# A change to a kernel

A Trainium2 kernel in Tile for eight cores. Each change is traced through the code before it is run; then its result is given, and at the end why.

## The inputs

From the reference program:

~~~python
kernel_name = 'mk_flamingo_gated_d1_seqx_r4_00dab9'
~~~

The reference program's inputs, by name, type and shape, before any split over the cores:

~~~text
x: bfloat16 [4, 512, 512]
ctx_512: bfloat16 [4, 512, 128]
g_xattn: bfloat16 [1]
g_ffn: bfloat16 [1]
L0_xattn_Wq: bfloat16 [512, 512]
L0_xattn_Wkv_expand: bfloat16 [1024, 128]
L0_xattn_Wout: bfloat16 [512, 512]
L0_ffn_w_gating: bfloat16 [2, 512, 2048]
L0_ffn_w_linear: bfloat16 [2048, 512]
~~~

## The kernel

This version passes the check below.

~~~python
import numpy as np
import ml_dtypes
import concourse.tile as tile
import concourse.bass as bass
from concourse import mybir
from concourse.masks import make_identity
from concourse.libnrt import ArmIdentity
from concourse.kernels.custom_comms.operand import get_peer_info
ALL = ("core_a", "core_b", "hbm")
BF = mybir.dt.bfloat16
F32 = mybir.dt.float32
U16 = mybir.dt.uint16
I32 = mybir.dt.int32
ALU = mybir.AluOpType
ACT = mybir.ActivationFunctionType
POOL = mybir.EngineType.Pool
SCALE = float(1.0 / np.sqrt(np.float32(32.0)))
EPS = 1e-5
def input_shard_spec():
    return {
        "x": (("core_a", "core_b"), None, None),
        "ctx_512": (("core_a", "core_b"), None, None),
        "L0_ffn_w_gating": (None, None, ALL),
        "L0_ffn_w_linear": (ALL, None),
    }
def quant_bf16(nc, eng, tmp, out, in_, n):
    t = tmp.tile([128, n], U16, name="qt")
    m = tmp.tile([128, n], BF, name="qm")
    r = tmp.tile([128, n], BF, name="qr")
    nc.vector.tensor_scalar(out=t[:], in0=in_.bitcast(U16), scalar1=0x7F80, scalar2=0x40,
                            op0=ALU.bitwise_and, op1=ALU.bitwise_or)
    nc.vector.tensor_scalar(out=m[:], in0=t[:].bitcast(BF), scalar1=1.5 * 2.0 ** -6, scalar2=16.0,
                            op0=ALU.max, op1=ALU.mult)
    eng.tensor_tensor(out=r[:], in0=in_, in1=m[:], op=ALU.add)
    eng.tensor_tensor(out=out, in0=r[:], in1=m[:], op=ALU.subtract)
def kernel(tc, ins, outs):
    nc = tc.nc
    x, ctx = ins["x"], ins["ctx_512"]
    wq, wkv, wout = ins["L0_xattn_Wq"], ins["L0_xattn_Wkv_expand"], ins["L0_xattn_Wout"]
    wg, wl = ins["L0_ffn_w_gating"], ins["L0_ffn_w_linear"]
    gx, gf = ins["g_xattn"], ins["g_ffn"]
    out = outs[0]
    groups = [list(range(8))]
    pid = nc.sync.partition_id()
    par = nc.sync.snap(pid % 2) if hasattr(nc.sync, "snap") else pid % 2
    tri = (np.arange(128)[:, None] <= (2 * np.arange(64)[None, :] + np.arange(2)[:, None, None]))
    mask_d = nc.inline_tensor(tri.astype(ml_dtypes.bfloat16), name="mask_tri")
    with (
        tc.sbuf_pool(name="const", bufs=1) as const,
        tc.sbuf_pool(name="work", bufs=2) as work,
        tc.sbuf_pool(name="qtmp", bufs=2) as qtmp,
    ):
        wg_sb = const.tile([128, 2, 4, 256], BF, name="wg_sb")
        for g in range(2):
            nc.scalar.dma_start(out=wg_sb[:, g], in_=wg[g].rearrange("(k p) f -> p k f", p=128))
        wl_sb = const.tile([128, 2, 512], BF, name="wl_sb")
        x_sb = const.tile([128, 2, 512], BF, name="x_sb")
        xv = x[0].rearrange("(b p two) d -> p b two d", p=128, two=2)
        nc.sync.dma_start(out=x_sb[:], in_=xv[:, :, bass.ds(par, 1), :].rearrange("p b o d -> p b (o d)"))
        wq_sb = const.tile([128, 4, 512], BF, name="wq_sb")
        nc.sync.dma_start(out=wq_sb[:], in_=wq.rearrange("(k p) f -> p k f", p=128))
        ctx_sb = const.tile([128, 4, 128], BF, name="ctx_sb")
        nc.sync.dma_start(out=ctx_sb[:], in_=ctx[0].rearrange("(k p) f -> p k f", p=128))
        wkv_sb = const.tile([128, 8, 128], BF, name="wkv_sb")
        nc.sync.dma_start(out=wkv_sb[:], in_=wkv.rearrange("(k p) f -> p k f", p=128))
        nc.scalar.dma_start(out=wl_sb[:], in_=wl.rearrange("(k p) f -> p k f", p=128))
        wout_sb = const.tile([128, 4, 512], BF, name="wout_sb")
        nc.scalar.dma_start(out=wout_sb[:], in_=wout.rearrange("(k p) f -> p k f", p=128))
        mask = const.tile([128, 64], BF, name="mask")
        nc.sync.dma_start(out=mask[:], in_=mask_d[bass.ds(par, 1)].rearrange("o p c -> p (o c)"))
        g_sb = const.tile([128, 2], BF, name="g_sb")
        nc.sync.dma_start(out=g_sb[:, 0:1], in_=gx.rearrange("(o a) -> o a", o=1).to_broadcast((128, 1)))
        nc.sync.dma_start(out=g_sb[:, 1:2], in_=gf.rearrange("(o a) -> o a", o=1).to_broadcast((128, 1)))
        th = const.tile([128, 2], F32, name="th")
        nc.scalar.activation(out=th[:], in_=g_sb[:], func=ACT.Tanh)
        ident = const.tile([128, 128], BF, name="ident")
        make_identity(nc, ident[:])
        neghalf = const.tile([128, 1], F32, name="neghalf")
        nc.gpsimd.memset(neghalf[:], -0.5)
        wgq = [const.tile([128, 2, 4, 128], BF, name=f"wgq{h}") for h in range(2)]
        wlq = const.tile([128, 1024], BF, name="wlq")
        wga = [const.tile([128, 8, 1024], BF, name=f"wga{h}") for h in range(2)]
        wla = const.tile([128, 8, 1024], BF, name="wla")
        for h in range(2):
            for g in range(2):
                quant_bf16(nc, nc.vector, qtmp, wgq[h][:, g].rearrange("p k f -> p (k f)"),
                           wg_sb[:, g, :, h * 128:(h + 1) * 128], 512) if False else None
        for h in range(2):
            wc = const.tile([128, 2, 4, 128], BF, name=f"wc{h}")
            nc.gpsimd.tensor_copy(out=wc[:], in_=wg_sb[:, :, :, h * 128:(h + 1) * 128])
            quant_bf16(nc, nc.vector, qtmp, wgq[h][:].rearrange("p g k f -> p (g k f)"),
                       wc[:].rearrange("p g k f -> p (g k f)"), 1024)
        quant_bf16(nc, nc.vector, qtmp, wlq[:], wl_sb[:].rearrange("p k f -> p (k f)"), 1024)
        with tc.collective(replica_groups=groups, shared_outs=[wga[0][:], wga[1][:], wla[:]], sems=3) as cc:
            srcs = [wgq[0][:].rearrange("p g k f -> p (g k f)"), wgq[1][:].rearrange("p g k f -> p (g k f)"), wlq[:]]
            dsts = [wga[0], wga[1], wla]
            incs = []
            for i in range(3):
                incs.append(cc.remote_dma_broadcast_einops(dsts[i][:], srcs[i], remote_sem=cc.sems[i],
                                                           repeat="R p f -> S p R f"))
            for i in range(3):
                cc.wait_inc(cc.sems[i], incs[i], acquire=[dsts[i][:]])
        with (
            tc.psum_pool(name="ps_t", bufs=2) as ps_t,
            tc.psum_pool(name="ps_a", bufs=2) as ps_a,
            tc.psum_pool(name="ps_s", bufs=2) as ps_s,
        ):
            def transpose_to(dst, srcs):
                pt = ps_t.tile([128, 512], BF, name="pt")
                for i, s in enumerate(srcs):
                    nc.tensor.transpose(pt[:, i * 128:(i + 1) * 128], s, ident[:])
                nc.any.tensor_copy(out=dst, in_=pt[:, :128 * len(srcs)])
            def layernorm_stats(src, name):
                st = work.tile([128, 6], F32, name=name + "st")
                mv = work.tile([128, 2], F32, name=name + "mv")
                ve = work.tile([128, 1], F32, name=name + "ve")
                rstd = work.tile([128, 1], F32, name=name + "rs")
                nc.vector.bn_stats(out=st[:], in_=src)
                nc.vector.bn_aggr(out=mv[:], in_=st[:])
                nc.vector.tensor_scalar(out=ve[:], in0=mv[:, 1:2], scalar1=EPS, scalar2=None, op0=ALU.add)
                nc.gpsimd.tensor_tensor(out=rstd[:], in0=ve[:], in1=neghalf[:], op=ALU.pow)
                return mv[:, 0:1], rstd[:]
            xnT = const.tile([128, 4, 256], BF, name="xnT")
            for b in range(2):
                mean, rstd = layernorm_stats(x_sb[:, b, :], "l1")
                xn = work.tile([128, 512], BF, name="xn")
                nc.vector.tensor_scalar(out=xn[:], in0=x_sb[:, b, :], scalar1=mean, scalar2=rstd,
                                        op0=ALU.subtract, op1=ALU.mult)
                transpose_to(xnT[:, :, b * 128:(b + 1) * 128],
                             [xn[:, i * 128:(i + 1) * 128] for i in range(4)])
            wqT = const.tile([128, 4, 512], BF, name="wqT")
            for i in range(4):
                transpose_to(wqT[:, i, :], [wq_sb[:, o, i * 128:(i + 1) * 128] for o in range(4)])
            ctxT = const.tile([128, 512], BF, name="ctxT")
            transpose_to(ctxT[:], [ctx_sb[:, k, :] for k in range(4)])
            wkvT = const.tile([128, 1024], BF, name="wkvT")
            for i in range(2):
                transpose_to(wkvT[:, i * 512:(i + 1) * 512], [wkv_sb[:, 4 * i + k, :] for k in range(4)])
            woutT = const.tile([128, 4, 512], BF, name="woutT")
            for i in range(4):
                transpose_to(woutT[:, i, :], [wout_sb[:, o, i * 128:(i + 1) * 128] for o in range(4)])
            kT = const.tile([128, 4, 512], BF, name="kT")
            qpad = const.tile([128, 4, 4, 256], BF, name="qpad")
            nc.gpsimd.memset(qpad[:], 0.0)
            v1 = const.tile([128, 4, 16, 33], BF, name="v1")
            nc.gpsimd.memset(v1[:], 1.0)
            P = const.tile([128, 16, 768], BF, name="P")
            for lo in (256, 640):
                nc.gpsimd.memset(P[:, :, lo:lo + 64], 0.0)
            for k in range(4):
                pv = ps_a.tile([128, 512], F32, name="pa")
                nc.tensor.matmul(pv[:], lhsT=ctxT[:, k * 128:(k + 1) * 128], rhs=wkvT[:, 512:1024], start=True, stop=True)
                nc.any.tensor_copy(out=v1[:, k, :, 0:32], in_=pv[:].rearrange("p (h d) -> p h d", d=32))
            for g in range(4):
                pk = ps_a.tile([128, 512], F32, name="pa")
                nc.tensor.matmul(pk[:], lhsT=wkvT[:, g * 128:(g + 1) * 128], rhs=ctxT[:], start=True, stop=True)
                nc.any.tensor_copy(out=kT[:, g, :], in_=pk[:])
                pq = ps_a.tile([128, 512], F32, name="pa")
                for i in range(4):
                    nc.tensor.matmul(pq[:, :256], lhsT=wqT[:, i, g * 128:(g + 1) * 128], rhs=xnT[:, i, :],
                                     start=(i == 0), stop=(i == 3))
                for h in range(4):
                    nc.any.tensor_copy(out=qpad[32 * h:32 * h + 32, g, h, :], in_=pq[32 * h:32 * h + 32, :256])
            KB = [(0, 0, 256), (320, 64, 192), (512, 128, 128), (704, 192, 64)]
            for g in range(4):
                for h in range(4):
                    hh = 4 * g + h
                    s = ps_s.tile([128, 1024], F32, name="s")
                    pos = [0, 256, 512, 640]
                    for kb in range(4):
                        _, q0, n = KB[kb]
                        nc.tensor.matmul(s[:, pos[kb]:pos[kb] + n], lhsT=kT[:, g, kb * 128:(kb + 1) * 128],
                                         rhs=qpad[:, g, h, q0:256], start=True, stop=True)
                    for kb in range(4):
                        dst, q0, n = KB[kb]
                        nc.scalar.activation(out=P[:, hh, dst:dst + n], in_=s[:, pos[kb]:pos[kb] + n],
                                             func=ACT.Exp, scale=SCALE)
                for kb in range(4):
                    dst = KB[kb][0]
                    nc.vector.tensor_tensor(out=P[:, 4 * g:4 * g + 4, dst:dst + 64],
                                            in0=P[:, 4 * g:4 * g + 4, dst:dst + 64],
                                            in1=mask[:].unsqueeze(1).to_broadcast((128, 4, 64)), op=ALU.mult)
            attnT = const.tile([128, 4, 256], BF, name="attnT")
            x1 = const.tile([128, 2, 512], F32, name="x1")
            xqT = const.tile([128, 4, 256], BF, name="xqT")
            BLK = [[0, 256], [128, 384, 512, 640]]
            for b in range(2):
                at = work.tile([128, 16, 32], BF, name="at")
                for half in range(2):
                    po = ps_a.tile([128, 512], F32, name="pa")
                    pov = po[:, :264].rearrange("p (h c) -> p h c", c=33)
                    for h8 in range(8):
                        hh = half * 8 + h8
                        n = len(BLK[b])
                        for j, off in enumerate(BLK[b]):
                            nc.tensor.matmul(pov[:, h8, :], lhsT=P[:, hh, off:off + 128], rhs=v1[:, j, hh, :],
                                             start=(j == 0), stop=(j == n - 1))
                    rec = work.tile([128, 8, 1], F32, name="rec")
                    nc.vector.reciprocal(out=rec[:], in_=pov[:, :, 32:33])
                    nc.vector.tensor_tensor(out=at[:, half * 8:half * 8 + 8, :], in0=pov[:, :, 0:32],
                                            in1=rec[:].to_broadcast((128, 8, 32)), op=ALU.mult)
                atf = at[:].rearrange("p h d -> p (h d)")
                transpose_to(attnT[:, :, b * 128:(b + 1) * 128], [atf[:, i * 128:(i + 1) * 128] for i in range(4)])
                pa = ps_a.tile([128, 512], F32, name="pa")
                for i in range(4):
                    nc.tensor.matmul(pa[:], lhsT=attnT[:, i, b * 128:(b + 1) * 128], rhs=woutT[:, i, :],
                                     start=(i == 0), stop=(i == 3))
                nc.vector.scalar_tensor_tensor(out=x1[:, b, :], in0=pa[:], scalar=th[:, 0:1], in1=x_sb[:, b, :],
                                               op0=ALU.mult, op1=ALU.add)
                mean, rstd = layernorm_stats(x1[:, b, :], "l2")
                xn = work.tile([128, 512], F32, name="xn2")
                nc.vector.tensor_scalar(out=xn[:], in0=x1[:, b, :], scalar1=mean, scalar2=rstd,
                                        op0=ALU.subtract, op1=ALU.mult)
                t = work.tile([128, 512], I32, name="x2t")
                nc.vector.tensor_scalar(out=t[:], in0=xn[:].bitcast(I32), scalar1=0x7F800000, scalar2=0x00400000,
                                        op0=ALU.bitwise_and, op1=ALU.bitwise_or)
                m = work.tile([128, 512], F32, name="x2m")
                nc.vector.tensor_scalar(out=m[:], in0=t[:].bitcast(F32), scalar1=1.5 * 2.0 ** -6, scalar2=2.0 ** 20,
                                        op0=ALU.max, op1=ALU.mult)
                r = work.tile([128, 512], F32, name="x2r")
                nc.vector.tensor_tensor(out=r[:], in0=xn[:], in1=m[:], op=ALU.add)
                xq = work.tile([128, 512], BF, name="xq")
                nc.vector.tensor_tensor(out=xq[:], in0=r[:], in1=m[:], op=ALU.subtract)
                transpose_to(xqT[:, :, b * 128:(b + 1) * 128], [xq[:, i * 128:(i + 1) * 128] for i in range(4)])
        recv = const.tile([128, 4, 2, 2, 512], BF, name="recv")
        nc.gpsimd.memset(recv[:], 0.0)
        aq = const.tile([128, 16, 256], BF, name="aq")
        o_sb = [const.tile([128, 512], BF, name=f"o{b}") for b in range(2)]
        with (
            tc.psum_pool(name="ps_g", bufs=4) as ps_g,
            tc.psum_pool(name="ps_y", bufs=1) as ps_y,
        ):
            for c in range(16):
                h, r = c // 8, c % 8
                w = wga[h][:, r, :].rearrange("p (g k f) -> p g k f", g=2, k=4)
                pg = ps_g.tile([128, 2, 256], F32, name="pg")
                for g in range(2):
                    for k in range(4):
                        nc.tensor.matmul(pg[:, g, :], lhsT=w[:, g, k, :], rhs=xqT[:, k, :],
                                         start=(k == 0), stop=(k == 3))
                ge = work.tile([128, 256], BF, name="ge")
                nc.scalar.activation(out=ge[:], in_=pg[:, 0, :], func=ACT.Gelu_apprx_tanh)
                a = work.tile([128, 256], BF, name="a")
                nc.vector.tensor_tensor(out=a[:], in0=pg[:, 1, :], in1=ge[:], op=ALU.mult)
                quant_bf16(nc, nc.vector, qtmp, aq[:, c, :], a[:], 256)
            for b in range(2):
                py = ps_y.tile([128, 512], F32, name=f"py{b}")
                for c in range(16):
                    h, r = c // 8, c % 8
                    nc.tensor.matmul(py[:], lhsT=aq[:, c, b * 128:(b + 1) * 128],
                                     rhs=wla[:, r, h * 512:(h + 1) * 512], start=(c == 0), stop=(c == 15))
                nc.vector.scalar_tensor_tensor(out=o_sb[b][:], in0=py[:], scalar=th[:, 1:2], in1=x1[:, b, :],
                                               op0=ALU.mult, op1=ALU.add)
        outv = out.rearrange("b (k p two) d -> p b k two d", p=128, two=2)
        with tc.collective(replica_groups=groups, shared_outs=[recv[:]], sems=2) as cc:
            for b in range(2):
                for arm in tc.SwitchCoreId([POOL], n=128):
                    rank = arm.logical % 8
                    dst = next(a for a in map(lambda k: ArmIdentity(k, n=128), range(128))
                               if a.logical == arm.logical - rank)
                    if rank == 0:
                        cc.wait_entry_barrier(synchronizes=[recv[:]])
                        total = 0
                        for k in range(128):
                            a = ArmIdentity(k, n=128)
                            if a.logical // 8 == arm.logical // 8 and a.logical != arm.logical:
                                total += get_peer_info(a.pa, arm.pa).peer_dma_mask.bit_count()
                        cc.wait_inc(cc.sems[b], total, acquire=[recv[:, :, b]])
                    else:
                        info = get_peer_info(arm.pa, dst.pa)
                        cc.remote_dma(recv[:, rank // 2, b, rank % 2, :], o_sb[b][:], remote_sem=cc.sems[b],
                                      pid=dst.pa.pnc, routing_id=dst.pa.rid, dma_engine_mask=info.peer_dma_mask)
                nc.sync.dma_start(out=outv[:, 0, b, 0, :], in_=o_sb[b][:])
                nc.sync.dma_start(out=outv[:, 0, b, 1, :], in_=recv[:, 0, b, 1, :])
                nc.sync.dma_start(out=outv[:, 1:4, b].rearrange("p b two d -> p b (two d)"),
                                  in_=recv[:, 1:4, b].rearrange("p b two d -> p b (two d)"))
~~~

## The check

Each version is built for the chip and then run in the instruction-level simulator with its race detector on. The run must end, and the outputs must be finite and agree with the reference within bounds. A version can fail by a data race, a semaphore race, a deadlock, NaN or inf, wrong values, a read of memory that it has not written, or a refusal by the build. The simulator fills memory that was never written with NaN and refuses most reads of bytes that still belong to an earlier tile. Tile gives a tile its slot at its first write; tiles of one tag take their slots in the order in which the code first writes them, while other ready work may be reordered; a deadlock over slots is found when the kernel is built.

## Change 1, to the kernel above

~~~diff
--- before.py
+++ after.py
@@ -16,6 +16,7 @@
 POOL = mybir.EngineType.Pool
 SCALE = float(1.0 / np.sqrt(np.float32(32.0)))
 EPS = 1e-5
+MIN16 = 1.5 * 2.0 ** -6
 def input_shard_spec():
     return {
         "x": (("core_a", "core_b"), None, None),
@@ -23,16 +24,16 @@
         "L0_ffn_w_gating": (None, None, ALL),
         "L0_ffn_w_linear": (ALL, None),
     }
-def quant_bf16(nc, eng, tmp, out, in_, n):
-    t = tmp.tile([128, n], U16, name="qt")
-    m = tmp.tile([128, n], BF, name="qm")
-    r = tmp.tile([128, n], BF, name="qr")
+def quant_bf16(nc, tmp, out, in_, shape, tag):
+    t = tmp.tile([128] + shape, U16, name="qt" + tag)
+    m = tmp.tile([128] + shape, BF, name="qm" + tag)
+    r = tmp.tile([128] + shape, BF, name="qr" + tag)
     nc.vector.tensor_scalar(out=t[:], in0=in_.bitcast(U16), scalar1=0x7F80, scalar2=0x40,
                             op0=ALU.bitwise_and, op1=ALU.bitwise_or)
-    nc.vector.tensor_scalar(out=m[:], in0=t[:].bitcast(BF), scalar1=1.5 * 2.0 ** -6, scalar2=16.0,
+    nc.vector.tensor_scalar(out=m[:], in0=t[:].bitcast(BF), scalar1=MIN16, scalar2=16.0,
                             op0=ALU.max, op1=ALU.mult)
-    eng.tensor_tensor(out=r[:], in0=in_, in1=m[:], op=ALU.add)
-    eng.tensor_tensor(out=out, in0=r[:], in1=m[:], op=ALU.subtract)
+    nc.vector.tensor_tensor(out=r[:], in0=in_, in1=m[:], op=ALU.add)
+    nc.vector.tensor_tensor(out=out, in0=r[:], in1=m[:], op=ALU.subtract)
 def kernel(tc, ins, outs):
     nc = tc.nc
     x, ctx = ins["x"], ins["ctx_512"]
@@ -42,55 +43,189 @@
     out = outs[0]
     groups = [list(range(8))]
     pid = nc.sync.partition_id()
-    par = nc.sync.snap(pid % 2) if hasattr(nc.sync, "snap") else pid % 2
+    par = nc.sync.snap(pid % 2)
     tri = (np.arange(128)[:, None] <= (2 * np.arange(64)[None, :] + np.arange(2)[:, None, None]))
-    mask_d = nc.inline_tensor(tri.astype(ml_dtypes.bfloat16), name="mask_tri")
+    hm = np.broadcast_to(np.arange(128)[:, None] // 32 == np.arange(4)[None, :], (2, 128, 4))
+    mask_d = nc.inline_tensor(np.concatenate([tri, tri, hm], axis=2).astype(ml_dtypes.bfloat16), name="mask_tri")
     with (
         tc.sbuf_pool(name="const", bufs=1) as const,
         tc.sbuf_pool(name="work", bufs=2) as work,
         tc.sbuf_pool(name="qtmp", bufs=2) as qtmp,
+        tc.psum_pool(name="ps_t", bufs=2) as ps_t,
+        tc.psum_pool(name="ps_a", bufs=2) as ps_a,
+        tc.psum_pool(name="ps_s", bufs=2) as ps_s,
     ):
+        ctx_sb = const.tile([128, 4, 128], BF, name="ctx_sb")
+        nc.scalar.dma_start(out=ctx_sb[:], in_=ctx[0].rearrange("(p k) f -> p k f", p=128))
+        wkv_sb = const.tile([128, 8, 128], BF, name="wkv_sb")
+        nc.scalar.dma_start(out=wkv_sb[:], in_=wkv.rearrange("(p k) f -> p k f", p=128))
+        x_sb = const.tile([128, 2, 512], BF, name="x_sb")
+        xv = x[0].rearrange("(b p two) d -> p b two d", p=128, two=2)
+        nc.sync.dma_start(out=x_sb[:], in_=xv[:, :, bass.ds(par, 1), :].rearrange("p b o d -> p b (o d)"))
+        wq_sb = const.tile([128, 4, 512], BF, name="wq_sb")
+        nc.scalar.dma_start(out=wq_sb[:], in_=wq.rearrange("(k p) f -> p k f", p=128))
+        mask = const.tile([128, 132], BF, name="mask")
+        nc.sync.dma_start(out=mask[:], in_=mask_d[bass.ds(par, 1)].rearrange("o p c -> p (o c)"))
+        g_sb = const.tile([128, 2], BF, name="g_sb")
+        nc.sync.dma_start(out=g_sb[:, 0:1], in_=gx.rearrange("(o a) -> o a", o=1).to_broadcast((128, 1)))
+        nc.sync.dma_start(out=g_sb[:, 1:2], in_=gf.rearrange("(o a) -> o a", o=1).to_broadcast((128, 1)))
         wg_sb = const.tile([128, 2, 4, 256], BF, name="wg_sb")
         for g in range(2):
             nc.scalar.dma_start(out=wg_sb[:, g], in_=wg[g].rearrange("(k p) f -> p k f", p=128))
         wl_sb = const.tile([128, 2, 512], BF, name="wl_sb")
-        x_sb = const.tile([128, 2, 512], BF, name="x_sb")
-        xv = x[0].rearrange("(b p two) d -> p b two d", p=128, two=2)
-        nc.sync.dma_start(out=x_sb[:], in_=xv[:, :, bass.ds(par, 1), :].rearrange("p b o d -> p b (o d)"))
-        wq_sb = const.tile([128, 4, 512], BF, name="wq_sb")
-        nc.sync.dma_start(out=wq_sb[:], in_=wq.rearrange("(k p) f -> p k f", p=128))
-        ctx_sb = const.tile([128, 4, 128], BF, name="ctx_sb")
-        nc.sync.dma_start(out=ctx_sb[:], in_=ctx[0].rearrange("(k p) f -> p k f", p=128))
-        wkv_sb = const.tile([128, 8, 128], BF, name="wkv_sb")
-        nc.sync.dma_start(out=wkv_sb[:], in_=wkv.rearrange("(k p) f -> p k f", p=128))
-        nc.scalar.dma_start(out=wl_sb[:], in_=wl.rearrange("(k p) f -> p k f", p=128))
+        nc.sync.dma_start(out=wl_sb[:], in_=wl.rearrange("(k p) f -> p k f", p=128))
         wout_sb = const.tile([128, 4, 512], BF, name="wout_sb")
-        nc.scalar.dma_start(out=wout_sb[:], in_=wout.rearrange("(k p) f -> p k f", p=128))
-        mask = const.tile([128, 64], BF, name="mask")
-        nc.sync.dma_start(out=mask[:], in_=mask_d[bass.ds(par, 1)].rearrange("o p c -> p (o c)"))
-        g_sb = const.tile([128, 2], BF, name="g_sb")
-        nc.sync.dma_start(out=g_sb[:, 0:1], in_=gx.rearrange("(o a) -> o a", o=1).to_broadcast((128, 1)))
-        nc.sync.dma_start(out=g_sb[:, 1:2], in_=gf.rearrange("(o a) -> o a", o=1).to_broadcast((128, 1)))
+        nc.sync.dma_start(out=wout_sb[:], in_=wout.rearrange("(k p) f -> p k f", p=128))
+        warm = const.tile([128, 512], BF, name="warm")
+        nc.vector.memset(warm[:], 0.0)
+        ident = const.tile([128, 128], BF, name="ident")
+        make_identity(nc, ident[:])
+        v1 = const.tile([128, 4, 16, 33], BF, name="v1")
+        nc.gpsimd.memset(v1[:, :, :, 32:33], 1.0)
+        P = [const.tile([128, 16, 256], BF, name="P0"), const.tile([128, 16, 512], BF, name="P1")]
+        for b in range(2):
+            nc.gpsimd.memset(P[b][:, :, 0:64].bitcast(F32), 0.0)
         th = const.tile([128, 2], F32, name="th")
         nc.scalar.activation(out=th[:], in_=g_sb[:], func=ACT.Tanh)
-        ident = const.tile([128, 128], BF, name="ident")
-        make_identity(nc, ident[:])
-        neghalf = const.tile([128, 1], F32, name="neghalf")
-        nc.gpsimd.memset(neghalf[:], -0.5)
+        hm32 = const.tile([128, 4], F32, name="hm32")
+        nc.gpsimd.tensor_copy(out=hm32[:], in_=mask[:, 128:132])
+        pw = ps_a.tile([128, 512], F32, name="pa")
+        for i in range(10):
+            nc.tensor.matmul(pw[:], lhsT=warm[:, 0:128], rhs=warm[:], start=True, stop=True)
+        def transposes(srcs):
+            pt = ps_t.tile([128, 1024], BF, name="pt")
+            for i, s in enumerate(srcs):
+                nc.tensor.transpose(pt[:, i * 128:(i + 1) * 128], s, ident[:])
+            return pt
+        def layernorm_stats(src, name):
+            st = work.tile([128, 6], F32, name=name + "st")
+            mv = work.tile([128, 2], F32, name=name + "mv")
+            rstd = work.tile([128, 1], F32, name=name + "rs")
+            nc.vector.bn_stats(out=st[:], in_=src)
+            nc.vector.bn_aggr(out=mv[:], in_=st[:])
+            nc.gpsimd.tensor_scalar(out=rstd[:], in0=mv[:, 1:2], scalar1=EPS, scalar2=-0.5,
+                                    op0=ALU.add, op1=ALU.pow)
+            return mv[:, 0:1], rstd[:]
+        ctxT = const.tile([128, 512], BF, name="ctxT")
+        pt = transposes([ctx_sb[:, k, :] for k in range(4)])
+        nc.scalar.copy(out=ctxT[:].rearrange("f (p k) -> f p k", k=4),
+                       in_=pt[:, :512].rearrange("f (k p) -> f p k", k=4))
+        wkvT = const.tile([128, 1024], BF, name="wkvT")
+        pt = transposes([wkv_sb[:, k, :] for k in range(8)])
+        nc.scalar.copy(out=wkvT[:].rearrange("f (p k) -> f p k", k=8),
+                       in_=pt[:].rearrange("f (k p) -> f p k", k=8))
+        xnT = const.tile([128, 4, 256], BF, name="xnT")
+        for b in range(2):
+            mean, rstd = layernorm_stats(x_sb[:, b, :], "l1")
+            xn = work.tile([128, 512], BF, name="xn")
+            nc.vector.tensor_scalar(out=xn[:], in0=x_sb[:, b, :], scalar1=mean, scalar2=rstd,
+                                    op0=ALU.subtract, op1=ALU.mult)
+            pt = transposes([xn[:, i * 128:(i + 1) * 128] for i in range(4)])
+            nc.vector.tensor_copy(out=xnT[:, :, b * 128:(b + 1) * 128],
+                                  in_=pt[:, :512].rearrange("p (i c) -> p i c", i=4))
+        kT = const.tile([128, 4, 512], BF, name="kT")
+        for g in range(4):
+            pk = ps_a.tile([128, 512], F32, name="pa")
+            nc.tensor.matmul(pk[:], lhsT=wkvT[:, g * 128:(g + 1) * 128], rhs=ctxT[:], start=True, stop=True)
+            nc.scalar.copy(out=kT[:, g, :], in_=pk[:])
+        wqT = const.tile([128, 4, 512], BF, name="wqT")
+        for i in range(0, 4, 2):
+            pt = transposes([wq_sb[:, o, (i + j) * 128:(i + j + 1) * 128] for j in range(2) for o in range(4)])
+            nc.vector.tensor_copy(out=wqT[:, i:i + 2, :].rearrange("p i o -> p (i o)"), in_=pt[:])
+        qpad = const.tile([128, 4, 4, 256], BF, name="qpad")
+        for g in range(4):
+            pq = ps_a.tile([128, 512], F32, name="pa")
+            for i in range(4):
+                nc.tensor.matmul(pq[:, :256], lhsT=wqT[:, i, g * 128:(g + 1) * 128], rhs=xnT[:, i, :],
+                                 start=(i == 0), stop=(i == 3))
+            qT = work.tile([128, 256], BF, name="qT")
+            nc.scalar.copy(out=qT[:], in_=pq[:, :256])
+            for h in range(4):
+                nc.vector.tensor_scalar(out=qpad[:, g, h, :], in0=qT[:], scalar1=hm32[:, h:h + 1], scalar2=None,
+                                        op0=ALU.mult)
+        def attn0(g):
+            s = ps_s.tile([128, 1024], F32, name="s")
+            for h in range(4):
+                o = (h // 2) * 512 + (h % 2) * 192
+                nc.tensor.matmul(s[:, o:o + 64], lhsT=kT[:, g, 128:256], rhs=qpad[:, g, h, 64:128],
+                                 start=True, stop=True)
+                nc.tensor.matmul(s[:, o + 64:o + 192], lhsT=kT[:, g, 0:128], rhs=qpad[:, g, h, 0:128],
+                                 start=True, stop=True)
+            dst = P[0][:, 4 * g:4 * g + 4]
+            nc.scalar.activation(
+                out=dst[:, :, 64:256].rearrange("p (b h) c -> p b h c", b=2),
+                in_=s[:].rearrange("p (b c) -> p b c", b=2)[:, :, :384].rearrange("p b (h c) -> p b h c", h=2),
+                func=ACT.Exp, scale=SCALE)
+            nc.vector.tensor_tensor(out=dst[:, :, 64:192], in0=dst[:, :, 64:192],
+                                    in1=mask[:, 0:128].unsqueeze(1).to_broadcast((128, 4, 128)), op=ALU.mult)
+        def attn1(g, hp):
+            s = ps_s.tile([128, 1024], F32, name="s")
+            for j in range(2):
+                h, o = 2 * hp + j, 512 * j
+                for kb, c, q0, n in ((3, 0, 192, 64), (2, 64, 128, 128), (1, 192, 128, 128), (0, 320, 128, 128)):
+                    nc.tensor.matmul(s[:, o + c:o + c + n], lhsT=kT[:, g, kb * 128:(kb + 1) * 128],
+                                     rhs=qpad[:, g, h, q0:q0 + n], start=True, stop=True)
+            dst = P[1][:, 4 * g + 2 * hp:4 * g + 2 * hp + 2]
+            nc.scalar.activation(out=dst[:, :, 64:512], in_=s[:].rearrange("p (b c) -> p b c", b=2)[:, :, :448],
+                                 func=ACT.Exp, scale=SCALE)
+            nc.vector.tensor_tensor(out=dst[:, :, 64:192], in0=dst[:, :, 64:192],
+                                    in1=mask[:, 0:128].unsqueeze(1).to_broadcast((128, 2, 128)), op=ALU.mult)
+        at = [const.tile([128, 16, 32], BF, name=f"at{b}") for b in range(2)]
+        rec = const.tile([128, 2, 16], F32, name="rec")
+        def av(b, half):
+            n = 2 * b + 2
+            po = ps_a.tile([128, 512], F32, name="pa")
+            pov = po[:, :264].rearrange("p (h c) -> p h c", c=33)
+            for h8 in range(8):
+                hh = half * 8 + h8
+                for j in range(n):
+                    nc.tensor.matmul(pov[:, h8, :], lhsT=P[b][:, hh, j * 128:(j + 1) * 128],
+                                     rhs=v1[:, n - 1 - j, hh, :], start=(j == 0), stop=(j == n - 1))
+            rc = rec[:, b, half * 8:half * 8 + 8]
+            nc.vector.reciprocal(out=rc.unsqueeze(2), in_=pov[:, :, 32:33])
+            nc.vector.tensor_tensor(out=at[b][:, half * 8:half * 8 + 8, :], in0=pov[:, :, 0:32],
+                                    in1=rc.unsqueeze(2).to_broadcast((128, 8, 32)), op=ALU.mult)
+        attnT = const.tile([128, 2, 512], BF, name="attnT")
+        x1 = const.tile([128, 2, 512], F32, name="x1")
+        xqT = const.tile([128, 2, 512], BF, name="xqT")
+        def post(b):
+            atf = at[b][:].rearrange("p h d -> p (h d)")
+            pt = transposes([atf[:, i * 128:(i + 1) * 128] for i in range(4)])
+            nc.vector.tensor_copy(out=attnT[:, b, :], in_=pt[:, :512])
+            pa = ps_a.tile([128, 512], F32, name="pa")
+            for i in range(4):
+                nc.tensor.matmul(pa[:], lhsT=attnT[:, b, i * 128:(i + 1) * 128], rhs=woutT[:, i, :],
+                                 start=(i == 0), stop=(i == 3))
+            nc.vector.scalar_tensor_tensor(out=x1[:, b, :], in0=pa[:], scalar=th[:, 0:1], in1=x_sb[:, b, :],
+                                           op0=ALU.mult, op1=ALU.add)
+            mean, rstd = layernorm_stats(x1[:, b, :], "l2")
+            xn = work.tile([128, 512], F32, name="xn2")
+            nc.vector.tensor_scalar(out=xn[:], in0=x1[:, b, :], scalar1=mean, scalar2=rstd,
+                                    op0=ALU.subtract, op1=ALU.mult)
+            t = work.tile([128, 512], I32, name="x2t")
+            nc.vector.tensor_scalar(out=t[:], in0=xn[:].bitcast(I32), scalar1=0x7F800000, scalar2=0x00400000,
+                                    op0=ALU.bitwise_and, op1=ALU.bitwise_or)
+            m = work.tile([128, 512], F32, name="x2m")
+            nc.vector.tensor_scalar(out=m[:], in0=t[:].bitcast(F32), scalar1=MIN16, scalar2=2.0 ** 20,
+                                    op0=ALU.max, op1=ALU.mult)
+            r = work.tile([128, 512], F32, name="x2r")
+            nc.vector.tensor_tensor(out=r[:], in0=xn[:], in1=m[:], op=ALU.add)
+            xq = work.tile([128, 512], BF, name="xq")
+            nc.vector.tensor_tensor(out=xq[:], in0=r[:], in1=m[:], op=ALU.subtract)
+            pt = transposes([xq[:, i * 128:(i + 1) * 128] for i in range(4)])
+            nc.vector.tensor_copy(out=xqT[:, b, :], in_=pt[:, :512])
+        for g in range(4):
+            attn0(g)
         wgq = [const.tile([128, 2, 4, 128], BF, name=f"wgq{h}") for h in range(2)]
         wlq = const.tile([128, 1024], BF, name="wlq")
         wga = [const.tile([128, 8, 1024], BF, name=f"wga{h}") for h in range(2)]
         wla = const.tile([128, 8, 1024], BF, name="wla")
         for h in range(2):
             for g in range(2):
-                quant_bf16(nc, nc.vector, qtmp, wgq[h][:, g].rearrange("p k f -> p (k f)"),
-                           wg_sb[:, g, :, h * 128:(h + 1) * 128], 512) if False else None
-        for h in range(2):
-            wc = const.tile([128, 2, 4, 128], BF, name=f"wc{h}")
-            nc.gpsimd.tensor_copy(out=wc[:], in_=wg_sb[:, :, :, h * 128:(h + 1) * 128])
-            quant_bf16(nc, nc.vector, qtmp, wgq[h][:].rearrange("p g k f -> p (g k f)"),
-                       wc[:].rearrange("p g k f -> p (g k f)"), 1024)
-        quant_bf16(nc, nc.vector, qtmp, wlq[:], wl_sb[:].rearrange("p k f -> p (k f)"), 1024)
+                quant_bf16(nc, qtmp, wgq[h][:, g], wg_sb[:, g, :, h * 128:(h + 1) * 128], [4, 128], "w")
+        for i in range(2):
+            quant_bf16(nc, qtmp, wlq[:, i * 512:(i + 1) * 512].rearrange("p (k f) -> p k f", k=4),
+                       wl_sb[:, i, :].rearrange("p (k f) -> p k f", k=4), [4, 128], "w")
         with tc.collective(replica_groups=groups, shared_outs=[wga[0][:], wga[1][:], wla[:]], sems=3) as cc:
             srcs = [wgq[0][:].rearrange("p g k f -> p (g k f)"), wgq[1][:].rearrange("p g k f -> p (g k f)"), wlq[:]]
             dsts = [wga[0], wga[1], wla]
@@ -100,177 +235,81 @@
                                                            repeat="R p f -> S p R f"))
             for i in range(3):
                 cc.wait_inc(cc.sems[i], incs[i], acquire=[dsts[i][:]])
-        with (
-            tc.psum_pool(name="ps_t", bufs=2) as ps_t,
-            tc.psum_pool(name="ps_a", bufs=2) as ps_a,
-            tc.psum_pool(name="ps_s", bufs=2) as ps_s,
-        ):
-            def transpose_to(dst, srcs):
-                pt = ps_t.tile([128, 512], BF, name="pt")
-                for i, s in enumerate(srcs):
-                    nc.tensor.transpose(pt[:, i * 128:(i + 1) * 128], s, ident[:])
-                nc.any.tensor_copy(out=dst, in_=pt[:, :128 * len(srcs)])
-            def layernorm_stats(src, name):
-                st = work.tile([128, 6], F32, name=name + "st")
-                mv = work.tile([128, 2], F32, name=name + "mv")
-                ve = work.tile([128, 1], F32, name=name + "ve")
-                rstd = work.tile([128, 1], F32, name=name + "rs")
-                nc.vector.bn_stats(out=st[:], in_=src)
-                nc.vector.bn_aggr(out=mv[:], in_=st[:])
-                nc.vector.tensor_scalar(out=ve[:], in0=mv[:, 1:2], scalar1=EPS, scalar2=None, op0=ALU.add)
-                nc.gpsimd.tensor_tensor(out=rstd[:], in0=ve[:], in1=neghalf[:], op=ALU.pow)
-                return mv[:, 0:1], rstd[:]
-            xnT = const.tile([128, 4, 256], BF, name="xnT")
-            for b in range(2):
-                mean, rstd = layernorm_stats(x_sb[:, b, :], "l1")
-                xn = work.tile([128, 512], BF, name="xn")
-                nc.vector.tensor_scalar(out=xn[:], in0=x_sb[:, b, :], scalar1=mean, scalar2=rstd,
-                                        op0=ALU.subtract, op1=ALU.mult)
-                transpose_to(xnT[:, :, b * 128:(b + 1) * 128],
-                             [xn[:, i * 128:(i + 1) * 128] for i in range(4)])
-            wqT = const.tile([128, 4, 512], BF, name="wqT")
-            for i in range(4):
-                transpose_to(wqT[:, i, :], [wq_sb[:, o, i * 128:(i + 1) * 128] for o in range(4)])
-            ctxT = const.tile([128, 512], BF, name="ctxT")
-            transpose_to(ctxT[:], [ctx_sb[:, k, :] for k in range(4)])
-            wkvT = const.tile([128, 1024], BF, name="wkvT")
-            for i in range(2):
-                transpose_to(wkvT[:, i * 512:(i + 1) * 512], [wkv_sb[:, 4 * i + k, :] for k in range(4)])
-            woutT = const.tile([128, 4, 512], BF, name="woutT")
-            for i in range(4):
-                transpose_to(woutT[:, i, :], [wout_sb[:, o, i * 128:(i + 1) * 128] for o in range(4)])
-            kT = const.tile([128, 4, 512], BF, name="kT")
-            qpad = const.tile([128, 4, 4, 256], BF, name="qpad")
-            nc.gpsimd.memset(qpad[:], 0.0)
-            v1 = const.tile([128, 4, 16, 33], BF, name="v1")
-            nc.gpsimd.memset(v1[:], 1.0)
-            P = const.tile([128, 16, 768], BF, name="P")
-            for lo in (256, 640):
-                nc.gpsimd.memset(P[:, :, lo:lo + 64], 0.0)
-            for k in range(4):
-                pv = ps_a.tile([128, 512], F32, name="pa")
-                nc.tensor.matmul(pv[:], lhsT=ctxT[:, k * 128:(k + 1) * 128], rhs=wkvT[:, 512:1024], start=True, stop=True)
-                nc.any.tensor_copy(out=v1[:, k, :, 0:32], in_=pv[:].rearrange("p (h d) -> p h d", d=32))
-            for g in range(4):
-                pk = ps_a.tile([128, 512], F32, name="pa")
-                nc.tensor.matmul(pk[:], lhsT=wkvT[:, g * 128:(g + 1) * 128], rhs=ctxT[:], start=True, stop=True)
-                nc.any.tensor_copy(out=kT[:, g, :], in_=pk[:])
-                pq = ps_a.tile([128, 512], F32, name="pa")
-                for i in range(4):
-                    nc.tensor.matmul(pq[:, :256], lhsT=wqT[:, i, g * 128:(g + 1) * 128], rhs=xnT[:, i, :],
-                                     start=(i == 0), stop=(i == 3))
-                for h in range(4):
-                    nc.any.tensor_copy(out=qpad[32 * h:32 * h + 32, g, h, :], in_=pq[32 * h:32 * h + 32, :256])
-            KB = [(0, 0, 256), (320, 64, 192), (512, 128, 128), (704, 192, 64)]
-            for g in range(4):
-                for h in range(4):
-                    hh = 4 * g + h
-                    s = ps_s.tile([128, 1024], F32, name="s")
-                    pos = [0, 256, 512, 640]
-                    for kb in range(4):
-                        _, q0, n = KB[kb]
-                        nc.tensor.matmul(s[:, pos[kb]:pos[kb] + n], lhsT=kT[:, g, kb * 128:(kb + 1) * 128],
-                                         rhs=qpad[:, g, h, q0:256], start=True, stop=True)
-                    for kb in range(4):
-                        dst, q0, n = KB[kb]
-                        nc.scalar.activation(out=P[:, hh, dst:dst + n], in_=s[:, pos[kb]:pos[kb] + n],
-                                             func=ACT.Exp, scale=SCALE)
-                for kb in range(4):
-                    dst = KB[kb][0]
-                    nc.vector.tensor_tensor(out=P[:, 4 * g:4 * g + 4, dst:dst + 64],
-                                            in0=P[:, 4 * g:4 * g + 4, dst:dst + 64],
-                                            in1=mask[:].unsqueeze(1).to_broadcast((128, 4, 64)), op=ALU.mult)
-            attnT = const.tile([128, 4, 256], BF, name="attnT")
-            x1 = const.tile([128, 2, 512], F32, name="x1")
-            xqT = const.tile([128, 4, 256], BF, name="xqT")
-            BLK = [[0, 256], [128, 384, 512, 640]]
-            for b in range(2):
-                at = work.tile([128, 16, 32], BF, name="at")
-                for half in range(2):
-                    po = ps_a.tile([128, 512], F32, name="pa")
-                    pov = po[:, :264].rearrange("p (h c) -> p h c", c=33)
-                    for h8 in range(8):
-                        hh = half * 8 + h8
-                        n = len(BLK[b])
-                        for j, off in enumerate(BLK[b]):
-                            nc.tensor.matmul(pov[:, h8, :], lhsT=P[:, hh, off:off + 128], rhs=v1[:, j, hh, :],
-                                             start=(j == 0), stop=(j == n - 1))
-                    rec = work.tile([128, 8, 1], F32, name="rec")
-                    nc.vector.reciprocal(out=rec[:], in_=pov[:, :, 32:33])
-                    nc.vector.tensor_tensor(out=at[:, half * 8:half * 8 + 8, :], in0=pov[:, :, 0:32],
-                                            in1=rec[:].to_broadcast((128, 8, 32)), op=ALU.mult)
-                atf = at[:].rearrange("p h d -> p (h d)")
-                transpose_to(attnT[:, :, b * 128:(b + 1) * 128], [atf[:, i * 128:(i + 1) * 128] for i in range(4)])
-                pa = ps_a.tile([128, 512], F32, name="pa")
-                for i in range(4):
-                    nc.tensor.matmul(pa[:], lhsT=attnT[:, i, b * 128:(b + 1) * 128], rhs=woutT[:, i, :],
-                                     start=(i == 0), stop=(i == 3))
-                nc.vector.scalar_tensor_tensor(out=x1[:, b, :], in0=pa[:], scalar=th[:, 0:1], in1=x_sb[:, b, :],
-                                               op0=ALU.mult, op1=ALU.add)
-                mean, rstd = layernorm_stats(x1[:, b, :], "l2")
-                xn = work.tile([128, 512], F32, name="xn2")
-                nc.vector.tensor_scalar(out=xn[:], in0=x1[:, b, :], scalar1=mean, scalar2=rstd,
-                                        op0=ALU.subtract, op1=ALU.mult)
-                t = work.tile([128, 512], I32, name="x2t")
-                nc.vector.tensor_scalar(out=t[:], in0=xn[:].bitcast(I32), scalar1=0x7F800000, scalar2=0x00400000,
-                                        op0=ALU.bitwise_and, op1=ALU.bitwise_or)
-                m = work.tile([128, 512], F32, name="x2m")
-                nc.vector.tensor_scalar(out=m[:], in0=t[:].bitcast(F32), scalar1=1.5 * 2.0 ** -6, scalar2=2.0 ** 20,
-                                        op0=ALU.max, op1=ALU.mult)
-                r = work.tile([128, 512], F32, name="x2r")
-                nc.vector.tensor_tensor(out=r[:], in0=xn[:], in1=m[:], op=ALU.add)
-                xq = work.tile([128, 512], BF, name="xq")
-                nc.vector.tensor_tensor(out=xq[:], in0=r[:], in1=m[:], op=ALU.subtract)
-                transpose_to(xqT[:, :, b * 128:(b + 1) * 128], [xq[:, i * 128:(i + 1) * 128] for i in range(4)])
-        recv = const.tile([128, 4, 2, 2, 512], BF, name="recv")
-        nc.gpsimd.memset(recv[:], 0.0)
-        aq = const.tile([128, 16, 256], BF, name="aq")
+        for k in range(4):
+            pv = ps_a.tile([128, 512], F32, name="pa")
+            nc.tensor.matmul(pv[:], lhsT=ctxT[:, k * 128:(k + 1) * 128], rhs=wkvT[:, 512:1024], start=True, stop=True)
+            nc.scalar.copy(out=v1[:, k, :, 0:32], in_=pv[:].rearrange("p (h d) -> p h d", d=32))
+        woutT = const.tile([128, 4, 512], BF, name="woutT")
+        for i in range(0, 4, 2):
+            pt = transposes([wout_sb[:, o, (i + j) * 128:(i + j + 1) * 128] for j in range(2) for o in range(4)])
+            nc.vector.tensor_copy(out=woutT[:, i:i + 2, :].rearrange("p i o -> p (i o)"), in_=pt[:])
+        for half in range(2):
+            av(0, half)
+        post(0)
+        for g in range(4):
+            for hp in range(2):
+                attn1(g, hp)
+        for half in range(2):
+            av(1, half)
+        post(1)
+        aq = [const.tile([128, 16, 128], BF, name=f"aq{b}") for b in range(2)]
+        def gate(b, h, rr):
+            s = ps_s.tile([128, 1024], F32, name="s")
+            for j in range(4):
+                w = wga[h][:, 4 * rr + j, :].rearrange("p (g k f) -> p g k f", g=2, k=4)
+                for g in range(2):
+                    o = g * 512 + j * 128
+                    for k in range(4):
+                        nc.tensor.matmul(s[:, o:o + 128], lhsT=w[:, g, k, :], rhs=xqT[:, b, k * 128:(k + 1) * 128],
+                                         start=(k == 0), stop=(k == 3))
+            ge = work.tile([128, 512], BF, name="ge")
+            nc.scalar.activation(out=ge[:], in_=s[:, 0:512], func=ACT.Gelu_apprx_tanh)
+            a = work.tile([128, 512], BF, name="a")
+            nc.vector.tensor_tensor(out=a[:], in0=s[:, 512:1024], in1=ge[:], op=ALU.mult)
+            quant_bf16(nc, qtmp, aq[b][:, 8 * h + 4 * rr:8 * h + 4 * rr + 4, :].rearrange("p c t -> p (c t)"),
+                       a[:], [512], "a")
         o_sb = [const.tile([128, 512], BF, name=f"o{b}") for b in range(2)]
-        with (
-            tc.psum_pool(name="ps_g", bufs=4) as ps_g,
-            tc.psum_pool(name="ps_y", bufs=1) as ps_y,
-        ):
+        def down(b, c0, n):
+            py = ps_a.tile([128, 512], F32, name="pa")
             for c in range(16):
                 h, r = c // 8, c % 8
-                w = wga[h][:, r, :].rearrange("p (g k f) -> p g k f", g=2, k=4)
-                pg = ps_g.tile([128, 2, 256], F32, name="pg")
-                for g in range(2):
-                    for k in range(4):
-                        nc.tensor.matmul(pg[:, g, :], lhsT=w[:, g, k, :], rhs=xqT[:, k, :],
-                                         start=(k == 0), stop=(k == 3))
-                ge = work.tile([128, 256], BF, name="ge")
-                nc.scalar.activation(out=ge[:], in_=pg[:, 0, :], func=ACT.Gelu_apprx_tanh)
-                a = work.tile([128, 256], BF, name="a")
-                nc.vector.tensor_tensor(out=a[:], in0=pg[:, 1, :], in1=ge[:], op=ALU.mult)
-                quant_bf16(nc, nc.vector, qtmp, aq[:, c, :], a[:], 256)
-            for b in range(2):
-                py = ps_y.tile([128, 512], F32, name=f"py{b}")
-                for c in range(16):
-                    h, r = c // 8, c % 8
-                    nc.tensor.matmul(py[:], lhsT=aq[:, c, b * 128:(b + 1) * 128],
-                                     rhs=wla[:, r, h * 512:(h + 1) * 512], start=(c == 0), stop=(c == 15))
-                nc.vector.scalar_tensor_tensor(out=o_sb[b][:], in0=py[:], scalar=th[:, 1:2], in1=x1[:, b, :],
-                                               op0=ALU.mult, op1=ALU.add)
+                nc.tensor.matmul(py[:, :n], lhsT=aq[b][:, c, :],
+                                 rhs=wla[:, r, h * 512 + c0:h * 512 + c0 + n], start=(c == 0), stop=(c == 15))
+            nc.vector.scalar_tensor_tensor(out=o_sb[b][:, c0:c0 + n], in0=py[:, :n], scalar=th[:, 1:2],
+                                           in1=x1[:, b, c0:c0 + n], op0=ALU.mult, op1=ALU.add)
+        for b in range(2):
+            for h in range(2):
+                for rr in range(2):
+                    gate(b, h, rr)
+        PIECES = [(0, 0, 512), (1, 0, 256), (1, 256, 256)]
+        for b, c0, n in PIECES:
+            down(b, c0, n)
+        recv = [const.tile([128, 4, 2, n], BF, name=f"recv{i}") for i, (b, c0, n) in enumerate(PIECES)]
         outv = out.rearrange("b (k p two) d -> p b k two d", p=128, two=2)
-        with tc.collective(replica_groups=groups, shared_outs=[recv[:]], sems=2) as cc:
-            for b in range(2):
+        with tc.collective(replica_groups=groups, shared_outs=[r[:] for r in recv], sems=len(PIECES)) as cc:
+            for i, (b, c0, n) in enumerate(PIECES):
                 for arm in tc.SwitchCoreId([POOL], n=128):
                     rank = arm.logical % 8
                     dst = next(a for a in map(lambda k: ArmIdentity(k, n=128), range(128))
                                if a.logical == arm.logical - rank)
                     if rank == 0:
-                        cc.wait_entry_barrier(synchronizes=[recv[:]])
+                        if i == 0:
+                            cc.wait_entry_barrier(synchronizes=[r[:] for r in recv])
                         total = 0
                         for k in range(128):
                             a = ArmIdentity(k, n=128)
                             if a.logical // 8 == arm.logical // 8 and a.logical != arm.logical:
                                 total += get_peer_info(a.pa, arm.pa).peer_dma_mask.bit_count()
-                        cc.wait_inc(cc.sems[b], total, acquire=[recv[:, :, b]])
+                        cc.wait_inc(cc.sems[i], total, acquire=[recv[i][:]])
                     else:
                         info = get_peer_info(arm.pa, dst.pa)
-                        cc.remote_dma(recv[:, rank // 2, b, rank % 2, :], o_sb[b][:], remote_sem=cc.sems[b],
-                                      pid=dst.pa.pnc, routing_id=dst.pa.rid, dma_engine_mask=info.peer_dma_mask)
-                nc.sync.dma_start(out=outv[:, 0, b, 0, :], in_=o_sb[b][:])
-                nc.sync.dma_start(out=outv[:, 0, b, 1, :], in_=recv[:, 0, b, 1, :])
-                nc.sync.dma_start(out=outv[:, 1:4, b].rearrange("p b two d -> p b (two d)"),
-                                  in_=recv[:, 1:4, b].rearrange("p b two d -> p b (two d)"))
+                        cc.remote_dma(recv[i][:, rank // 2, rank % 2, :], o_sb[b][:, c0:c0 + n],
+                                      remote_sem=cc.sems[i], pid=dst.pa.pnc, routing_id=dst.pa.rid,
+                                      dma_engine_mask=info.peer_dma_mask)
+        with tc.If(pid == 0):
+            for i, (b, c0, n) in enumerate(PIECES):
+                cs = slice(c0, c0 + n)
+                nc.sync.dma_start(out=outv[:, 0, b, 0, cs], in_=o_sb[b][:, cs])
+                nc.sync.dma_start(out=outv[:, 0, b, 1, cs], in_=recv[i][:, 0, 1, :])
+                for bb in range(1, 4):
+                    nc.sync.dma_start(out=outv[:, bb, b, :, cs], in_=recv[i][:, bb, :, :])
~~~

### Trace

1. Hunks in order.
 - `quant_bf16`: loses `eng`, gains `shape` and a tag suffix.
 - `mask_d`: widened to 132 columns.
 - PSUM pools: hoisted to one scope.
 - Loads: reordered; `ctx_sb` and `wkv_sb` use `(p k)`.
 - `warm` and `pw`: new.
 - `P`: split into `P0` and `P1`, with zero columns 0:64.
 - `rstd`: one Pool instruction.
 - `qpad`: built by multiplying with `hm32`.
 - Attention: split into `attn0`, `attn1`, `av`, `post`.
 - FFN: `gate` and `down` per token block.
 - `recv`: three tiles, no memset, three semaphores.
 - Entry barrier: only at `i == 0`.
 - Output: under `tc.If(pid == 0)`.

2. PSUM space. `ps_t` holds 1024 bf16 = 2048 B, one bank, times 2 = 2. `ps_a` holds 512 fp32, one bank, times 2 = 2. `ps_s` holds 1024 fp32, two banks, times 2 = 4. The total is exactly 8, and no other PSUM pool remains. It fits.

3. SBUF space in bytes per partition. Inputs, mask, warm, ident, `v1` 4224, P 24576 and the small tiles give about 49904. From `ctxT` to `xqT`, with `qpad` 8192 and `rec` 128: 31872. `wgq` 4096, `wlq` 2048, `wga` 32768, `wla` 16384, `woutT` 4096, `aq` 8192, `o` 2048 and `recv` 8192+4096+4096 give 86016. `work` is 2 × 12992 = 25984, `qtmp` 2 × 6144 = 12288. The sum is 206064, about 201.2 KiB. The Trainium skill (SBUF) leaves about 208 KiB, so it fits.

4. Does `(p k)` scramble keys? Row of `ctx` = 4p+k. The transpose of `ctx_sb[:, k, :]` lands at `pt[f, 128k+p]`. The copy writes `ctxT` at 4p+k from that place. Row 5 (p=1, k=1) comes from column 129 and lands at 5. For `wkv`, row 1023 = 8·127+7 comes from column 1023. Order is restored for both.

5. Mask. `tri` is (2,128,64), and `hm` broadcasts to (2,128,4); the concatenation is (2,128,132), and the slice `bass.ds(par, 1)` fills `[128, 132]`. `hm32` is an fp32 copy of columns 128:132, 1 where p//32 == h. `qpad[:, g, h, :]` is all of `qT` times that column, so every byte is written and foreign heads become 0. Starts are at partition 0 throughout.

6. `attn0`, g=0. h=0: o=0, kb1 for q 64..127 at 0:64, kb0 for q 0..127 at 64:192. h=1: o=192, ending at 384. h=3: o=704, ending at 896, inside the second bank. The activation reads 0:384 of each bank, all written. Heads map (b h)=0..3. P0 is 0:64 zero, 64:128 kb1, 128:256 kb0. Masking 64:192 covers kb1's diagonal (q 64..127) and kb0's (q 0..63). In `av(0)`, j=0 reads 0:128 with `v1[1]`, and j=1 reads 128:256 with `v1[0]`. This matches.

7. `attn1`. Columns c=0,64,192,320 with n=64,128,128,128 end at 448. Copied to 64:512 this gives kb3 at 64, kb2 at 128, kb1 at 256, kb0 at 384. Columns 0:64 (q 128..191 for kb3) are the memset zeros. The mask on 64:192 meets kb3's diagonal and kb2's q 128..191. `v1[3-j]` gives 3,2,1,0. Last trip g=3, hp=1 writes heads 14 and 15. It agrees.

8. Could start flags spoil neighbours in a bank? The skill's PSUM page says `first_mm` clears bits, not data. In `attn0` and `attn1` each group is one matmul. In `gate`, j is outermost: bank g runs k=0..3 for j=0 before j=1 starts there, and g=0 and g=1 are separate banks. No open group is cut.

9. Are all parts of `v1` written before `av`? The memset covers column 32, the four `pv` copies cover 0:32 for k=0..3, and both precede `av(0, 0)` in the code, so Tile tracks the dependency. `woutT` is filled before `post(0)`; its list position 4j+o matches `woutT[:, i+j, 128o:]`, as does `wqT`.

10. Slot cycle? `pa` is taken in order `pw`, 4 `pk`, 4 `pq`, 4 `pv`, two `po`, projection, two `po`, projection, three `py`. Each holder's evacuation needs only earlier `pa` tiles or other tags. `pw` has no reader, so its release follows its last matmul. `s` goes attn0 ×4, attn1 ×8, gate ×8; each is drained by its own exp or Gelu and multiply. `pt` in `post` is drained before the next one is needed. No cycle.

11. `post` and FFN layouts. `xqT[:, b]` holds feature block k at 128k and tokens inside, and `gate` reads exactly that. `aq[b]` index 8h+4rr+j equals `down`'s c for h=c//8, r=c%8. The last trip is 8+4+3=15. `down` covers columns 0:512, then 0:256 and 256:512. Quantisation of weights keeps the old order: `wlq` half i lies at 512i.

12. New operands. The Pool `tensor_scalar` with add and pow reads `mv` in SBUF. `qT`, `hm32` and `qpad` are SBUF. `nc.scalar.copy` reads PSUM and writes SBUF. The fp32 view of P columns 0:64 has even length and rows of 512 or 1024 B. The `pt` outputs are bf16 transposes in aligned runs of 128. None puts Pool on PSUM.

13. Does removing the `recv` memset expose unwritten bytes? Rank 0 receives ranks 1..7: slots [0,1], [1,0] up to [3,1]. Slot [0,0] is never written. Output reads are `recv[i][:, 0, 1, :]` and `bb` 1..3, so [0,0] is not read. Other cores receive nothing, but their reads sit in `tc.If(pid == 0)`. Closed.

14. Semaphores. Piece i uses `cc.sems[i]`, one wait per semaphore, with seven senders' engine counts as `total`. Sources cover 128 partitions as before. Does one barrier suffice? At i=0 it names all three tiles, before any receive wait, and nothing on rank 0 touches them in between. Pieces have separate tiles.

15. Cores 1 to 7 no longer write `out`. In the passing code core 3 wrote its own block at batch 0 and zeros elsewhere, so those copies could not match the full result; core 0's must be the one compared. `pid` lives on sync, and only sync DMAs stand in the block. The printed lines do not show how `==` lowers; the documented form is a comparison such as `rv < n`.

16. Weighing up: layouts, slots and space all close. The riskiest new access is the read of the unfilled `recv` tiles, closed by `with tc.If(pid == 0)` and `acquire=[recv[i][:]]`. What stays slightly open is the conditional and the single barrier. The forecast is that the version passes.

Verdict before the run: it passes the check (chance of passing: 77 in 100).

### Result

The version was refused by the build.

~~~text
AssertionError: tensor_scalar on nc.gpsimd: op0=add and op1=pow must each be one of bypass, add, subtract, mult, max, min, is_equal, is_gt, is_ge, is_le, is_lt, the Pool engine's TENSOR_SCALAR op set (neuron-cc: NCC_IXCG966 "Instruction engine check failed (Pool)"; a bit-vector op pair is a Vector-engine-only form there, NCC_IBIR766). not_equal and the bit-vector ops run on nc.vector.tensor_scalar; divide, pow, mod and abs_max on neither engine's tensor_scalar
~~~

## Trying a fix

The message refuses a `tensor_scalar` on `nc.gpsimd` whose `op1` is `pow`. The only such call is in `layernorm_stats`: `nc.gpsimd.tensor_scalar(out=rstd[:], in0=mv[:, 1:2], scalar1=EPS, scalar2=-0.5, op0=ALU.add, op1=ALU.pow)`. Step 12 checked only where its operands lie. `add` is in the listed Pool set, while `pow` is in neither engine's, so moving the call to `nc.vector` would not help. The change set this off by fusing two instructions and dropping `ve` and `neghalf`. A repair must supply variance plus `EPS` and then its power -0.5 through an accepted form: the passing kernel's Vector add into `ve` and Pool `tensor_tensor` with `neghalf`. The helper serves both `l1` and `l2`, so one edit mends all four calls. No other `pow` is printed.

~~~diff
--- before.py
+++ after.py
@@ -88,4 +88,6 @@
         th = const.tile([128, 2], F32, name="th")
         nc.scalar.activation(out=th[:], in_=g_sb[:], func=ACT.Tanh)
+        neghalf = const.tile([128, 1], F32, name="neghalf")
+        nc.gpsimd.memset(neghalf[:], -0.5)
         hm32 = const.tile([128, 4], F32, name="hm32")
         nc.gpsimd.tensor_copy(out=hm32[:], in_=mask[:, 128:132])
@@ -101,9 +103,10 @@
             st = work.tile([128, 6], F32, name=name + "st")
             mv = work.tile([128, 2], F32, name=name + "mv")
+            ve = work.tile([128, 1], F32, name=name + "ve")
             rstd = work.tile([128, 1], F32, name=name + "rs")
             nc.vector.bn_stats(out=st[:], in_=src)
             nc.vector.bn_aggr(out=mv[:], in_=st[:])
-            nc.gpsimd.tensor_scalar(out=rstd[:], in0=mv[:, 1:2], scalar1=EPS, scalar2=-0.5,
-                                    op0=ALU.add, op1=ALU.pow)
+            nc.vector.tensor_scalar(out=ve[:], in0=mv[:, 1:2], scalar1=EPS, scalar2=None, op0=ALU.add)
+            nc.gpsimd.tensor_tensor(out=rstd[:], in0=ve[:], in1=neghalf[:], op=ALU.pow)
             return mv[:, 0:1], rstd[:]
         ctxT = const.tile([128, 512], BF, name="ctxT")
~~~

Both restored instructions stand unchanged in the passing kernel, and `neghalf` is written before any call of the helper. The new tiles add well under 1 KiB per partition to the trace's 201.2 KiB, so space still holds, and both new intermediates are fully written. The refusal came early in the build, so later forms remain untried: `tc.If(pid == 0)`, the fp32 view of `P` and the single entry barrier. A pass is likely. Chance of passing: 77 in 100.

The patched version passed the check.

The run confirms that the build accepts the split form and that the outputs pass; the patched version was not run on a chip. The patch cures the fault for the check: the refused instruction is gone and the same power is computed. It gives up the fused single Pool instruction. The add could also stay on Pool as a `tensor_scalar` with `ALU.add` alone, a form that no run tried. `tc.If(pid == 0)` and the single barrier passed within the whole version. The fp32 view of `P` passed too, but the try was wrong to count it among the later forms: its memset stands in the code before the first call of `layernorm_stats`.

## Why change 1 failed

The rule comes from the message: each op of a `tensor_scalar` must be in the op set of the engine that it names, wherever its operands lie. Before the change, the Vector `tensor_scalar` did only the addition, and the power went through a Pool `tensor_tensor`, a form that this rule does not govern.

On a chip. The build refuses this version, so no program exists and nothing reaches a chip.

The trace in hindsight. Step 12 went wrong. It listed "The Pool `tensor_scalar` with add and pow reads `mv` in SBUF" and checked only the memory, leaving open whether that instruction accepts both ops. The diff showed the warning sign: the passing kernel took a longer way round for the power, and the change removed it. That detour hinted at a restriction without proving one.

Step 16 named the unfilled `recv` tiles as the riskiest new access, although the new op pair on a new instruction form was less supported by the passing kernel.

Step 15 left the lowering of `tc.If(pid == 0)` open. The patched version keeps that line and passes. In step 3, 49904, 31872, 86016, 25984 and 12288 do add to 206064, and the space conclusion holds.

To carry over. When a change adds a `tensor_scalar`, alters its ops or moves it to another engine, check each op against the op set of that instruction on that engine, apart from operand memory. `pow` accepted in a Pool `tensor_tensor` does not make it legal in a `tensor_scalar`.
